# A change to a kernel

A Trainium2 kernel in raw Bass. Each change is traced through the code before it is run; then its result is given, and at the end why.

## The inputs

From the reference program:

~~~python
kernel_name = 'mk_xattn_ffn_d1_seqx_r8_c86f24'
~~~

The reference program's inputs, by name, type and shape:

~~~text
x: float32 [16, 128, 256]
ctx_1024: float32 [16, 128, 128]
fside_BxSx2_0: float32 [16, 128, 2]
L0_xattn_Wq: float32 [256, 256]
L0_xattn_Wkv: float32 [128, 512]
L0_xattn_Wout: float32 [256, 256]
L0_xattn_bout: float32 [256]
L0_ffn_gate_w: float32 [256, 8]
L0_ffn_gate_b: float32 [8]
L0_ffn_w1: float32 [8, 256, 1024]
L0_ffn_b1: float32 [8, 1024]
L0_ffn_w2: float32 [8, 1024, 256]
L0_ffn_b2: float32 [8, 256]
~~~

## The kernel

This version passes the check below. Parts that the changes do not touch are left out, as marked.

~~~python
from contextlib import ExitStack
import math
import numpy as np
import concourse.bass as bass
from concourse import mybir
F32 = mybir.dt.float32
F16 = mybir.dt.float16
I32 = mybir.dt.int32
ALU = mybir.AluOpType
ACT = mybir.ActivationFunctionType
AX = mybir.AxisListType
P = 128
B = 16
D = 256
DC = D // P
CD = 128
H = 32
HD = D // H
SLOT = 32
ROWT = P // SLOT
HG = H // ROWT
UNITS = 8
UH = H // UNITS
VW = SLOT
HALF = UNITS // 2
NPB = 2
E = 8
F = 1024
FC = F // P
EPS = 1e-5
QS = 64.0
XS = 64.0
WS = 256.0
MROW = 3 * HD
EXP_SCALE = 1.0 / (QS * QS * math.sqrt(HD))
# ... lines 36 to 41 stand in the diff
def rsqrt(eng, var, y, t, ti, done, base):
    n = [0]
    def chain(ins):
        n[0] += 1
        ins.then_inc(done, 1)
        eng.wait_ge(done, base + n[0])
    chain(eng.tensor_scalar(t[:, 0], var, EPS, None, ALU.add))
    chain(eng.tensor_copy(t[:, 1], t[:, 0].bitcast(I32)))
    chain(eng.tensor_scalar(ti, t[:, 1], -0.5, RSQRT_MAGIC, ALU.mult, ALU.add))
    guess = ti.bitcast(F32)
    for i in range(3):
        y_in = guess if i == 0 else y
        chain(eng.tensor_tensor(t[:, 1], y_in, y_in, ALU.mult))
        chain(eng.tensor_tensor(t[:, 2], t[:, 1], t[:, 0], ALU.mult))
        chain(eng.tensor_scalar(t[:, 2], t[:, 2], -0.5, 1.5, ALU.mult, ALU.add))
        chain(eng.tensor_tensor(y, y_in, t[:, 2], ALU.mult))
def build(nc, x, ctx_in, pos, wq, wkv, wout, bout, gate_w, gate_b, w1, b1, w2, b2, out):
    with ExitStack() as ctx:
        def sb(name, shape, dt):
            return ctx.enter_context(nc.sbuf_tensor(name, shape, dt))
        x1 = sb("x1", [P, B * D], F32)
        logits = sb("logits", [P, B, E], F32)
        w1h = sb("w1h", [P, E * DC * F], F16)
        w1l = sb("w1l", [P, E * DC * F], F16)
        w2h = sb("w2h", [P, E * FC * D], F16)
        w2l = sb("w2l", [P, E * FC * D], F16)
        ident = sb("ident", [P, P], F32)
        ident16 = sb("ident16", [P, P], F16)
        x2_dram = nc.dram_tensor("x2_dram", (B * P, 2 * D), F16, kind="Internal").ap()
        y_dram = nc.dram_tensor("y_dram", (2 * B * P + TILES * P, D), F32, kind="Internal").ap()
        attention(nc, x, ctx_in, pos, wq, wkv, wout, bout, gate_w, gate_b, w1, w2,
                  x1, logits, w1h, w1l, w2h, w2l, ident, ident16, x2_dram)
        experts(nc, b1, b2, out, x1, logits, w1h, w1l, w2h, w2l, ident, ident16, x2_dram, y_dram)
def attention(nc, x, ctx_in, pos, wq, wkv, wout, bout, gate_w, gate_b, w1, w2,
              x1, logits, w1h, w1l, w2h, w2l, ident, ident16, x2_dram):
    w1_chunks = w1.rearrange("e (k p) f -> (e k) p f", p=P)
    w2_chunks = w2.rearrange("e (h c p) d -> (e h) p c d", p=P, h=2)
    with ExitStack() as ctx:
        def sb(name, shape, dt):
            return ctx.enter_context(nc.sbuf_tensor(name, shape, dt))
# ... lines 82 to 85 left out
        wq_sb = sb("wq_sb", [P, DC, D], F32)
        wkv_sb = sb("wkv_sb", [P, 2 * D], F32)
        wout_sb = sb("wout_sb", [P, DC, D], F32)
        bout_bc = sb("bout_bc", [P, D], F32)
        gw_sb = sb("gw_sb", [P, DC, E], F32)
        gb_bc = sb("gb_bc", [P, E], F32)
        pos_sb = sb("pos_sb", [P, B, 2], F32)
        cos8 = sb("cos8", [P, B * HD], F32)
        sin8 = sb("sin8", [P, B * HD], F32)
        bn1 = sb("bn1", [P, 6], F32)
        mv1 = sb("mv1", [P, B * 2], F32)
        rs1 = sb("rs1", [P, B], F32)
        nt1 = sb("nt1", [P, 3, B], F32)
        nt1i = sb("nt1i", [P, B], I32)
        bn2 = sb("bn2", [P, 6], F32)
# ... lines 101 to 107 stand in the diff
        xT = sb("xT", [P, 3, P], F32)
        qk = sb("qk", [P, 2, D], F32)
        qkc = sb("qkc", [P, 2, D], F32)
        qks = sb("qks", [P, 2, D], F32)
        qx = [sb(f"qx{i}", [P, H, SLOT], F16) for i in range(2)]
        kx = sb("kx", [P, H, SLOT], F16)
        qT = [sb(f"qT{i}", [P, HG, P], F16) for i in range(2)]
        kT = [sb(f"kT{i}", [P, HG, P], F16) for i in range(2)]
# ... lines 116 to 120 left out
        attn = sb("attn", [P, D], F32)
        turned = sb("turned", [P, DC, P], F32)
        x1b = sb("x1b", [P, D], F32)
        x2f = sb("x2f", [P, D], F32)
        x2 = sb("x2", [P, 2, 2 * D], F16)
        w1_stage = sb("w1_stage", [P, F], F32)
        w2_stage = sb("w2_stage", [P, F], F32)
        ang, turns, turns_i, sincos = [o_sb[0][:, i * P:(i + 1) * P].rearrange("p (k n) -> p k n", k=2) for i in range(4)]
        turns_i = turns_i.bitcast(I32)
        s_bank = [bank(f"s_bank{i}", [P, 512], F32) for i in range(2)]
        t_bank = [bank(f"t_bank{i}", [P, 512], F32) for i in range(2)]
        o_bank = bank("o_bank", [P, HALF * P], F32)
# ... lines 133 to 155 stand in the diff
            return 8 * b + (16 if par == 0 else 8)
        def run_steps(eng, step):
            for s in range(-1, 2):
                step(s, s % 2)
            with eng.Fori(1, B // 2 - 1) as pair:
                step(2 * pair, 0)
# ... lines 162 to 164 left out
        def has(b):
            return not isinstance(b, int) or 0 <= b < B
        def peeled(s):
            return isinstance(s, int)
        block = ctx.enter_context(nc.Block())
        @block.sync
        def _(sp):
            sp.dma_start(pos_sb[:], pos.rearrange("b p c -> p b c")).then_inc(pos_loaded, 16)
            sp.dma_start(x1[:, :].rearrange("p (b d) -> p b d", b=B),
                         x.rearrange("b p d -> p b d")).then_inc(x_loaded, 16)
            sp.dma_start(wq_sb[:], wq.rearrange("(c p) n -> p c n", p=P)).then_inc(small_loaded, 16)
            sp.dma_start(wkv_sb[:], wkv).then_inc(small_loaded, 16)
            wout_heads = wout.rearrange("(a i j d) n -> a j i d n", a=2, i=UH, d=HD)
            for u in range(UNITS):
                sp.dma_start(wout_sb[(u % HALF) * SLOT:(u % HALF + 1) * SLOT, u // HALF, :],
                             wout_heads[u % 2, u // 2]).then_inc(small_loaded, 16)
            sp.dma_start(gw_sb[:], gate_w.rearrange("(c p) n -> p c n", p=P)).then_inc(small_loaded, 16)
            sp.dma_start(bout_bc[:], bout.rearrange("(a d) -> a d", a=1).to_broadcast([P, D])).then_inc(small_loaded, 16)
            sp.dma_start(gb_bc[:], gate_b.rearrange("(a d) -> a d", a=1).to_broadcast([P, E])).then_inc(small_loaded, 16)
            def step(s, par):
                if has(s + 2):
                    if not peeled(s) or s >= 0:
                        sp.wait_ge(pe_xT, count(s, 1))
                    sp.dma_start(ctx_sb[:, par, :], ctx_in[s + 2] if peeled(s) else ctx_in[bass.ds(s + 2, 1)].rearrange("a p c -> (a p) c")).then_inc(ctx_loaded[par], 16)
                if has(s + 1):
                    if has(s):
                        sp.wait_ge(act_w, count(s, 2))
                        sp.wait_ge(pool_w, count(s, 2))
                    c = s + 1
                    one = w1_chunks[c] if peeled(s) else w1_chunks[bass.ds(c, 1)].rearrange("a p f -> (a p) f")
                    two = w2_chunks[c] if peeled(s) else w2_chunks[bass.ds(c, 1)].rearrange("a p c d -> (a p) c d")
                    sp.dma_start(w1_stage[:], one).then_inc(w1_loaded, 16)
                    sp.dma_start(w2_stage[:].rearrange("p (c d) -> p c d", d=D), two).then_inc(w2_loaded, 16)
                b = s - 2
                if has(b):
                    sp.wait_ge(pool_x2lo, count(b, 1))
                    sp.dma_start(x2_dram[bass.ds(b * P, P), :], x2[:, par, :]).then_inc(x2_stored[par], 16)
            sp.dma_start(ctx_sb[:, 0, :], ctx_in[0]).then_inc(ctx_loaded[0], 16)
            run_steps(sp, step)
            for i in range(2):
                sp.wait_ge(x2_stored[i], 16 * (B // 2))
        @block.gpsimd
        def _(pool):
            pool.memset(ident[:], 0.0).then_inc(setup_p, 1)
            pool.wait_ge(setup_p, 1)
            pool.affine_select(out=ident[:], in_=ident[:], compare_op=ALU.not_equal, fill=1.0, base=0,
                               pattern=[[-1, P]], channel_multiplier=1).then_inc(setup_p, 1)
            pool.wait_ge(setup_p, 2)
            pool.tensor_copy(ident16[:], ident[:]).then_inc(consts_ready, 1)
            pool.memset(qx[0][:], 0.0)
            pool.memset(qx[1][:], 0.0)
# ... lines 216 to 219 left out
            pool.memset(kx[:, :, MROW], QS).then_inc(slots_ready, 1)
            def alone():
                pool.wait_ge(consts_ready, 1)
            def add_bias(b):
                pool.wait_ge(dve_xhat, count(b, 1))
                alone()
                xb = x1[:, bass.ds(b * D, D)]
                pool.tensor_tensor(xb, xb, bout_bc[:], ALU.add).then_inc(pool_xb, 1)
            def step(s, par):
                b = s + 1
                if has(b):
                    pool.wait_ge(act_qk, count(b, 1))
                    if peeled(b) and b == 0:
                        pool.wait_ge(tables_ready, 1)
                    if not peeled(b) or b >= 1:
                        pool.wait_ge(act_hi, count(b - 1, 1))
                    for i in range(2):
                        src = qk[:, i, :].rearrange("p (h d) -> p h d", d=HD)
                        for dst, table in ((qkc, cos8), (qks, sin8)):
                            tab = table[:, bass.ds(b * HD, HD)].rearrange("p (a d) -> p a d", a=1).to_broadcast([P, H, HD])
                            pool.tensor_tensor(dst[:, i, :].rearrange("p (h d) -> p h d", d=HD), src, tab,
                                               ALU.mult).then_inc(pool_mul, 1)
                    pool.wait_ge(pool_mul, count(b, 4))
                    pairs_c = qkc[:].rearrange("p i (n e) -> p (i n) e", e=2)
# ... lines 244 to 254 stand in the diff
                    q4 = qx[1 - par][:].rearrange("p h (k d) -> p h k d", d=HD)
                    k4 = kx[:].rearrange("p h (k d) -> p h k d", d=HD)
                    pool.tensor_tensor(q4[:, :, 2, :], qkc[:, 0, :].rearrange("p (h d) -> p h d", d=HD), q4[:, :, 0, :],
# ... lines 258 to 263 stand in the diff
                    pool.tensor_tensor(w1l[:, bass.ds(s * F, F)], w1_stage[:], w1h[:, bass.ds(s * F, F)],
                                       ALU.subtract).then_inc(pool_w, 1)
                    pool.wait_ge(act_w, count(s, 2))
                    alone()
                    pool.tensor_tensor(w2l[:, bass.ds(s * F, F)], w2_stage[:], w2h[:, bass.ds(s * F, F)],
                                       ALU.subtract).then_inc(pool_w, 1)
                if has(s + 2):
                    add_bias(s + 2)
            pool.wait_ge(small_loaded, 16 * (5 + UNITS))
# ... lines 273 to 275 left out
        def _(act):
            act.wait_ge(setup_v, 12)
            act.activation(sincos[:], ang[:], ACT.Sin).then_inc(setup_a, 1)
            def exp_unit(b, u):
                act.wait_ge(pe_st, count(b, UNITS, u + 1))
                if not peeled(b) or b * UNITS + u >= NPB:
                    act.wait_ge(pe_av, count(b, UNITS, u + 1 - NPB))
                act.activation(probs[u % NPB][:], t_bank[u % 2][:], ACT.Exp, scale=EXP_SCALE).then_inc(act_exp, 1)
            def split_weights(s, k):
                stage, hi, ready = ((w1_stage, w1h, 1), (w2_stage, w2h, 2))[k]
                act.wait_ge(dve_ws, count(s, 2, ready))
                act.copy(hi[:, bass.ds(s * F, F)], stage[:]).then_inc(act_w, 1)
            def step(s, par):
                b = s + 1
                def values(k):
                    act.wait_ge(pe_av, count(s - 1, UNITS, (k + 1) * HALF))
                    if not peeled(s - 1) or s - 1 >= 1:
                        act.wait_ge(pe_oT, count(s - 2, 2, k + 1))
                    act.copy(o_sb[k][:], o_bank[:]).then_inc(act_o, 1)
                for u in range(UNITS):
# ... lines 296 to 299 left out
                    if u == 0 and has(b):
                        act.wait_ge(pe_xT, count(b, 1))
                        if not peeled(b) or b >= 1:
                            act.wait_ge(pe_v, count(b - 1, 1))
                        act.copy(xT[:], m0[:, 0:3 * P].rearrange("p (c t) -> p c t", c=3)).then_inc(act_xT, 1)
                    if u == 0 and has(s - 2):
                        c = s - 2
                        act.wait_ge(pe_attnT, count(c, 1))
# ... lines 308 to 332 stand in the diff
                        if not peeled(b) or b >= 1:
                            act.wait_ge(pe_tk, count(b - 1, 1))
                        if not peeled(b) or b >= 2:
                            act.wait_ge(pe_tq2, count(b - 2, 1))
                        q4 = qx[1 - par][:].rearrange("p h (k d) -> p h k d", d=HD)
                        k4 = kx[:].rearrange("p h (k d) -> p h k d", d=HD)
                        qr = qkc[:, 0, :].rearrange("p (h a d) -> p h a d", a=1, d=HD).to_broadcast([P, H, 2, HD])
# ... lines 340 to 345 stand in the diff
                    act.wait_ge(pe_v, count(b, 1))
                    if not peeled(b) or b >= 2:
# ... lines 348 to 356 stand in the diff
            n = [0]
            def chain(ins):
                n[0] += 1
                ins.then_inc(setup_v, 1)
                dve.wait_ge(setup_v, n[0])
            dve.wait_ge(pos_loaded, 16)
# ... lines 363 to 366 left out
            chain(dve.tensor_scalar(ang[:, 1, :], ang[:, 0, :], math.pi / 2, None, ALU.add))
            chain(dve.tensor_scalar(turns_i[:], ang[:], 1.0 / TWO_PI, None, ALU.mult))
            chain(dve.tensor_copy(turns[:], turns_i[:]))
            chain(dve.scalar_tensor_tensor(ang[:], turns[:], -TWO_PI, ang[:], ALU.mult, ALU.add))
            for sign, cmp in ((-1.0, ALU.is_gt), (1.0, ALU.is_lt)):
                chain(dve.tensor_scalar(turns[:], ang[:], -sign * math.pi, sign * TWO_PI, cmp, ALU.mult))
                chain(dve.tensor_tensor(ang[:], ang[:], turns[:], ALU.add))
            chain(dve.tensor_scalar(ang[:], ang[:], math.pi, -math.pi, ALU.min, ALU.max))
            dve.wait_ge(x_loaded, 16)
            for b in range(B):
                chain(dve.bn_stats(bn1[:], x1[:, b * D:(b + 1) * D]))
# ... lines 378 to 380 left out
            rsqrt(dve, var1, rs1[:], nt1, nt1i[:], setup_v, base)
            n[0] = base + RSQRT_OPS
            dve.wait_ge(setup_a, 1)
            c2 = cos8[:].rearrange("p (n e) -> p n e", e=2)
            s2 = sin8[:].rearrange("p (n e) -> p n e", e=2)
            dve.tensor_scalar(c2[:, :, 0], sincos[:, 1, :], QS, None, ALU.mult)
            dve.tensor_scalar(c2[:, :, 1], sincos[:, 1, :], QS, None, ALU.mult)
            dve.tensor_scalar(s2[:, :, 0], sincos[:, 0, :], QS, None, ALU.mult)
            dve.tensor_scalar(s2[:, :, 1], sincos[:, 0, :], -QS, None, ALU.mult).then_inc(tables_ready, 1)
# ... lines 390 to 395 stand in the diff
            mx_units = mx[:].rearrange("p (k g j) -> p k g j", k=2, j=ROWT)
            def divide(b, k):
                oT = m2[:].rearrange("p (n c) -> p n c", c=VW)
                dve.wait_ge(pe_oT, count(b, 2, k + 1))
                dve.reciprocal(recip[:], oT[:, :, HD]).then_inc(dve_rec, 1)
                dve.wait_ge(dve_rec, count(b, 2, k + 1))
                if k == 0 and (not peeled(b) or b >= 1):
                    dve.wait_ge(pe_attnT, count(b - 1, 1))
                dve.tensor_tensor(attn[:, k * P:(k + 1) * P].rearrange("p (n d) -> p n d", d=HD), oT[:, :, 0:HD],
                                  recip[:].rearrange("p (n a) -> p n a", a=1).to_broadcast([P, HALF * UH, HD]),
                                  ALU.mult).then_inc(dve_norm, 1)
            def step(s, par):
                for u in range(UNITS):
                    if has(s):
                        dve.wait_ge(pe_s, count(s, UNITS, u + 1))
                        if u == 0 and (not peeled(s) or s >= 1):
                            dve.wait_ge(dve_m, count(s - 1, 1))
# ... lines 413 to 433 stand in the diff
                        dve.tensor_scalar(mv2[:, 0:1], st2[:, 0:1], 0.5, None, ALU.mult)
                        dve.scalar_tensor_tensor(st2[:, 3:4], st2[:, 2:3], 0.25, st2[:, 2:3], ALU.mult, ALU.mult).then_inc(dve_stats, 1)
                        dve.wait_ge(dve_stats, count(b, 3, 2))
                        dve.scalar_tensor_tensor(mv2[:, 1:2], st2[:, 1:2], 1.0 / D, st2[:, 3:4], ALU.mult, ALU.add).then_inc(dve_stats, 1)
# ... lines 438 to 470 stand in the diff
            run_steps(dve, step)
        @block.tensor
        def _(pe):
            pe.wait_ge(consts_ready, 1)
            pe.wait_ge(small_loaded, 16 * (5 + UNITS))
            def pack_T(dst, src, done):
                for g in range(HG):
                    last = pe.transpose(dst[:, g * P:(g + 1) * P],
                                        src[:, g * ROWT:(g + 1) * ROWT, :].rearrange("p h d -> p (h d)"), ident16[:])
                last.then_inc(done, 1)
            def av(b, par, u):
                pe.wait_ge(act_exp, count(b, UNITS, u + 1))
                if u == 0:
                    pe.wait_ge(act_v, count(b, 1))
                if u % HALF == 0:
                    k = u // HALF
                    if not peeled(b) or b >= 1 or k == 1:
                        pe.wait_ge(act_o, count(b, 2, k))
                for i in range(UH):
                    h = ((u % 2) * UH + i) * ROWT + u // 2
                    last = pe.matmul(o_bank[SLOT * i:SLOT * (i + 1), (u % HALF) * P:(u % HALF + 1) * P],
                                     v[par][:, h, :], probs[u % NPB][:, i * P:(i + 1) * P], start=True, stop=True)
                last.then_inc(pe_av, 1)
            def turn_values(b, k):
                pe.wait_ge(act_o, count(b, 2, k + 1))
                for n in range(HALF):
                    last = pe.transpose(m2[:, n * P:(n + 1) * P], o_sb[k][:, n * P:(n + 1) * P], ident[:])
                last.then_inc(pe_oT, 1)
            def scores(out_bank, stat, mov, rows, u, done):
                j = u // 2
                for i in range(UH):
                    g = (u % 2) * UH + i
# ... lines 503 to 517 stand in the diff
                            pe.wait_ge(dve_tq2, count(b, 1))
                        if not peeled(b) or b * UNITS + u >= 2:
                            pe.wait_ge(act_exp, count(b, UNITS, u - 1))
# ... lines 521 to 613 stand in the diff
    with ExitStack() as ctx:
        def sb(name, shape, dt):
            return ctx.enter_context(nc.sbuf_tensor(name, shape, dt))
        def bank(name, shape, dt):
            return ctx.enter_context(nc.psum_tensor(name, shape, dt))
        def sem(name):
# ... lines 620 to 624 left out
        iota_i = sb("iota_i", [P, P], I32)
        iota_f = sb("iota_f", [P, P], F32)
        mark_i = sb("mark_i", [P, B], I32)
        marks = sb("marks", [P, 2, B], F32)
        pad_i = sb("pad_i", [P, TILES], I32)
# ... lines 630 to 647 left out
        slot_i = sb("slot_i", [P, 2, B], I32)
        place_i = sb("place_i", [P, 2, B], I32)
        place = sb("place", [P, 2, B], F32)
        tile_of = sb("tile_of", [P, 2, B], F32)
        tile_hot = sb("tile_hot", [P, 2, B, TILES], F16)
# ... lines 653 to 685 left out
        sems = {n: sem("e_" + n) for n in names}
        (consts, ranks_in, loaded, shifted, exp_ready, routed, ranks_ready, tile_eq_ready, b1_ready,
         tile_hot_ready, place_hot_ready, marks_in, ids_ready, pe_b1, table_ready, pool_hot, pool_tokens, pool_rows,
         pe_x, pe_h, pe_y, dve_x, dve_hi, dve_lo, dve_y, act_h, combined, stored) = [sems[n] for n in names]
# ... lines 690 to 697 left out
        def run_tiles(eng, step, engine=None, table=None, most=0):
# ... lines 699 to 720 left out
        def _(sp):
            sp.dma_start(b1_rows[:], b1.rearrange("e (c p) -> (e c) p", p=P)).then_inc(loaded, 16)
            sp.dma_start(b2_bc[:], b2.rearrange("(a e) d -> a (e d)", a=1).to_broadcast([P, E * D])).then_inc(loaded, 16)
# ... lines 724 to 732 left out
        def _(pool):
# ... lines 734 to 749 left out
            def column(dst, ids, i, done):
                pool.wait_ge(consts, CONSTS)
                pool.tensor_copy(dst[:], ids[:, bass.ds(i, 1)]).then_inc(done, 1)
# ... lines 753 to 756 left out
            def step(i, par, _):
                if within(i + 3):
# ... lines 759 to 763 left out
                    pool.indirect_dma_start(out=xg[tp][:], out_offset=None, in_=x2_dram,
                                            in_offset=bass.IndirectOffsetOnAxis(ap=tile_tokens[tp][:], axis=0)).then_inc(x_gathered[tp], 16)
# ... lines 766 to 774 left out
        def _(act):
# ... lines 776 to 779 left out
            def step(i, par, at):
# ... lines 781 to 783 left out
                for k in range(2):
# ... lines 785 to 787 left out
                    for c in range(4):
                        f = 4 * k + c
                        last = act.activation(h[1 - par][:, f * P:(f + 1) * P], h_bank[2 * (1 - par) + k][:, c * P:(c + 1) * P],
                                              ACT.Gelu_apprx_tanh, bias=b1T[:, bass.ds(at[1] + f, 1)], scale=1.0 / (XS * WS))
                    last.then_inc(act_h, 1)
            run_tiles(act, step, mybir.EngineType.Activation, b1_at, (E - 1) * FC)
            for b in range(B):
                act.wait_ge(combined, b + 1)
                act.dma_start(out[b], x1[:, b * D:(b + 1) * D]).then_inc(stored, 16)
            act.wait_ge(stored, 16 * B)
        @block.vector
        def _(dve):
            n = [0]
            def chain(ins):
                n[0] += 1
                ins.then_inc(routed, 1)
                dve.wait_ge(routed, n[0])
            full = [P, B, E]
            chain(dve.tensor_reduce(top[:], logits[:], AX.X, ALU.max))
            dve.tensor_tensor(prob[:], logits[:], bc(top[:], full, 2), ALU.subtract).then_inc(shifted, 1)
# ... lines 808 to 822 left out
            dve.tensor_tensor(chosen[:], first[:], second[:], ALU.add).then_inc(ranks_in, 1)
# ... lines 824 to 891 left out
            dve.wait_ge(loaded, 32)
            dve.wait_ge(table_ready, 3)
            def step(i, par, at):
                def split(t, tp, k):
                    half = slice(k * 512, (k + 1) * 512)
                    dve.wait_ge(act_h, count(t, 2, k + 1))
                    if k == 0 and (not isinstance(t, int) or t >= 2):
                        dve.wait_ge(pe_y, t - 1)
                    dve.tensor_scalar(hh[tp][:, half], h[tp][:, half], XS, None, ALU.mult).then_inc(dve_hi, 1)
                    dve.wait_ge(dve_hi, count(t, 2, k + 1))
                    dve.scalar_tensor_tensor(hl[tp][:, half], h[tp][:, half], XS, hh[tp][:, half],
                                             ALU.mult, ALU.subtract).then_inc(dve_lo, 1)
# ... lines 904 to 913 left out
                if within(i):
# ... lines 915 to 917 left out
                    dve.scalar_tensor_tensor(y[par][:], y_bank[par][:, 0:D], 1.0 / (XS * WS), b2_bc[:, bass.ds(at[0], D)],
                                             ALU.mult, ALU.add).then_inc(dve_y, 1)
            run_tiles(dve, step, mybir.EngineType.DVE, b2_at, (E - 1) * D)
            for b in range(B):
                q, j = divmod(b, QB)
                xb = x1[:, b * D:(b + 1) * D]
# ... lines 924 to 926 left out
                dve.scalar_tensor_tensor(xb, yq[q % 2][:, 1, j], weight[1][:, b:b + 1], xb, ALU.mult, ALU.add).then_inc(combined, 1)
        @block.tensor
        def _(pe):
            pe.wait_ge(loaded, 32)
            pe.transpose(h_bank[0][:, 0:E * FC], b1_rows[:], ident[0:E * FC, 0:E * FC]).then_inc(pe_b1, 1)
# ... lines 932 to 936 left out
            for k in range(2):
                pe.wait_ge(tile_hot_ready, k + 1)
                for b in range(B):
                    pe.wait_ge(place_hot_ready, k * B + b + 1)
                    last = pe.matmul(y_bank[1][:, 0:TILES], place_hot[:, k, b, :], tile_hot[:, k, b, :],
                                     start=(k == 0 and b == 0), stop=(k == 1 and b == B - 1))
            last.then_inc(marks_in, 1)
# ... lines 944 to 946 left out
            def step(i, par, at):
# ... lines 948 to 950 left out
                for f in range(FC):
                    k, c = divmod(f, 4)
                    if within(t):
# ... lines 954 to 956 left out
                        for m, (w, x, d) in enumerate(terms):
                            last = pe.matmul(h_bank[2 * tp + k][:, c * P:(c + 1) * P],
                                             w[:, bass.ds(at[1] + (d * F + f * P), P)], xgT[tp][:, x + d, :],
                                             start=(m == 0), stop=(m == len(terms) - 1))
                        if c == 3:
                            last.then_inc(pe_h, 1)
                    if f == 3 and within(i + 2):
# ... lines 964 to 966 left out
                        for n in range(2 * DC):
                            last = pe.transpose(x_bank[:, n * P:(n + 1) * P], xg[par][:, n * P:(n + 1) * P], ident16[:])
                        last.then_inc(pe_x, 1)
                    if within(i):
# ... lines 971 to 974 left out
                        for m, (a, w) in enumerate(((hh, w2h), (hl, w2h), (hh, w2l))):
                            last = pe.matmul(y_bank[par][:, 0:D], a[par][:, f * P:(f + 1) * P],
                                             w[:, bass.ds(at[0] + f * D, D)],
                                             start=(f == 0 and m == 0), stop=(f == FC - 1 and m == 2))
                if within(i):
                    last.then_inc(pe_y, 1)
# ... lines 981 to 1002 left out
~~~

## The check

Each version is built for the chip and then run in the instruction-level simulator with its race detector on. The run must end, and the outputs must be finite and agree with the reference within bounds. A version can fail by a data race, a semaphore race, a deadlock, NaN or inf, wrong values, a read of memory that it has not written, or a refusal by the build. The simulator fills memory that was never written with NaN and refuses most reads of bytes that still belong to an earlier tile.

## Change 1, to the kernel above

~~~diff
--- before.py
+++ after.py
@@ -36,6 +36,7 @@
 TWO_PI = 2.0 * math.pi
 TILES = 2 * B + E - 1
 RSQRT_OPS = 15
+CHAIN2 = 11
 RSQRT_MAGIC = float(0x5F3759DF)
 def count(b, per, k=None):
     return b * per + (per if k is None else k)
@@ -101,7 +102,7 @@
         st2 = sb("st2", [P, 4], F32)
         mv2 = sb("mv2", [P, 2], F32)
         rs2 = sb("rs2", [P, 1], F32)
-        nt2 = sb("nt2", [P, 3, 1], F32)
+        nt2 = sb("nt2", [P, 3], F32)
         nt2i = sb("nt2i", [P, 1], I32)
         ctx_sb = sb("ctx_sb", [P, 2, CD], F32)
         xhat = sb("xhat", [P, D], F32)
@@ -133,23 +134,21 @@
         m0 = bank("m0", [P, 512], F32)
         m1 = bank("m1", [P, 512], F32)
         m2 = bank("m2", [P, 512], F32)
+        m0_16 = m0[:, :].bitcast(F16)
         m1_16 = m1[:, :].bitcast(F16)
-        m2_16 = m2[:, :].bitcast(F16)
         names = """consts_ready setup_v setup_a setup_p x_loaded pos_loaded small_loaded
         w1_loaded w2_loaded tables_ready slots_ready
         pe_xT pe_qk pe_v pe_tk pe_tq1 pe_tq2 pe_s pe_st pe_av pe_oT pe_attnT pe_out pe_x2T pe_gate
-        act_xT act_qk act_v act_hi act_exp act_o act_attnT act_x2hi act_x2T act_w
-        dve_ws dve_max dve_m dve_tk dve_tq1 dve_tq2 dve_rec dve_norm dve_x1 dve_bn dve_stats dve_gate
-        dve_xhat pool_xb pool_mul pool_rope pool_lo dve_chain dve_x2 pool_x2lo pool_w
-        stored""".split()
+        act_xT act_qk act_v act_tk act_x1 act_hi act_exp act_o act_attnT act_x2hi act_x2T act_w
+        dve_ws dve_max dve_m dve_tq1 dve_tq2 dve_rec dve_norm dve_x1 dve_bn dve_stats dve_gate
+        dve_xhat pool_xb pool_mul pool_rope pool_lo dve_chain dve_x2 pool_x2lo pool_w""".split()
         sems = {n: sem(n) for n in names}
         (consts_ready, setup_v, setup_a, setup_p, x_loaded, pos_loaded, small_loaded,
          w1_loaded, w2_loaded, tables_ready, slots_ready,
          pe_xT, pe_qk, pe_v, pe_tk, pe_tq1, pe_tq2, pe_s, pe_st, pe_av, pe_oT, pe_attnT, pe_out, pe_x2T, pe_gate,
-         act_xT, act_qk, act_v, act_hi, act_exp, act_o, act_attnT, act_x2hi, act_x2T, act_w,
-         dve_ws, dve_max, dve_m, dve_tk, dve_tq1, dve_tq2, dve_rec, dve_norm, dve_x1, dve_bn, dve_stats, dve_gate,
-         dve_xhat, pool_xb, pool_mul, pool_rope, pool_lo, dve_chain, dve_x2, pool_x2lo, pool_w,
-         stored) = [sems[n] for n in names]
+         act_xT, act_qk, act_v, act_tk, act_x1, act_hi, act_exp, act_o, act_attnT, act_x2hi, act_x2T, act_w,
+         dve_ws, dve_max, dve_m, dve_tq1, dve_tq2, dve_rec, dve_norm, dve_x1, dve_bn, dve_stats, dve_gate,
+         dve_xhat, pool_xb, pool_mul, pool_rope, pool_lo, dve_chain, dve_x2, pool_x2lo, pool_w) = [sems[n] for n in names]
         ctx_loaded = [sem(f"ctx_loaded{i}") for i in range(2)]
         x2_stored = [sem(f"x2_stored{i}") for i in range(2)]
         def paired(b, par):
@@ -244,11 +243,6 @@
                     pairs_s = qks[:].rearrange("p i (n e) -> p (i n) e", e=2)
                     pool.tensor_tensor(pairs_c[:, :, 0], pairs_c[:, :, 0], pairs_s[:, :, 1], ALU.add)
                     pool.tensor_tensor(pairs_c[:, :, 1], pairs_c[:, :, 1], pairs_s[:, :, 0], ALU.add).then_inc(pool_rope, 1)
-                b = s - 2
-                if has(b):
-                    pool.wait_ge(act_x2hi, count(b, 1))
-                    pool.tensor_tensor(x2[:, par, D:2 * D], x2f[:], x2[:, par, 0:D],
-                                       ALU.subtract).then_inc(pool_x2lo, 1)
                 b = s + 1
                 if has(b):
                     pool.wait_ge(act_hi, count(b, 1))
@@ -258,6 +252,11 @@
                                        ALU.subtract)
                     pool.tensor_tensor(k4[:, :, 1, :], qkc[:, 1, :].rearrange("p (h d) -> p h d", d=HD), k4[:, :, 0, :],
                                        ALU.subtract).then_inc(pool_lo, 1)
+                b = s - 2
+                if has(b):
+                    pool.wait_ge(act_x2hi, count(b, 1))
+                    pool.tensor_tensor(x2[:, par, D:2 * D], x2f[:], x2[:, par, 0:D],
+                                       ALU.subtract).then_inc(pool_x2lo, 1)
                 if has(s):
                     pool.wait_ge(act_w, count(s, 2, 1))
                     alone()
@@ -308,25 +307,16 @@
                         if not peeled(c) or c >= 1:
                             act.wait_ge(pe_gate, count(c - 1, 1))
                         act.copy(turned[:], m2[:, 0:D].rearrange("p (c t) -> p c t", c=DC)).then_inc(act_attnT, 1)
-                    if u == 1 and has(s):
-                        split_weights(s, 0)
-                    if u == 3 and has(b):
+                    if u == 1 and has(b):
                         act.wait_ge(pe_qk, count(b, 1))
                         if not peeled(b) or b >= 1:
                             act.wait_ge(pool_mul, count(b - 1, 4))
                         act.copy(qk[:], m1[:].rearrange("p (i d) -> p i d", i=2)).then_inc(act_qk, 1)
-                    if u == 5 and has(s - 2):
+                    if u == 3 and has(s - 2):
                         c = s - 2
-                        act.wait_ge(dve_x2, count(c, 1))
-                        if not peeled(c) or c >= 2:
-                            act.wait_ge(x2_stored[par], paired(c - 2, par))
-                        act.copy(x2[:, par, 0:D], x2f[:]).then_inc(act_x2hi, 1)
-                    if u == 6 and has(s - 2):
-                        c = s - 2
-                        act.wait_ge(pe_x2T, count(c, 1))
-                        act.wait_ge(pe_out, count(c, 1))
-                        act.mul(turned[:], m0[:, 0:D].rearrange("p (c t) -> p c t", c=DC), 1.0 / XS).then_inc(act_x2T, 1)
-                    if u == 6 and has(b):
+                        act.wait_ge(dve_x1, count(c, 1))
+                        act.copy(x1[:, bass.ds(c * D, D)], x1b[:]).then_inc(act_x1, 1)
+                    if u == 5 and has(b):
                         act.wait_ge(pool_rope, count(b, 1))
                         if peeled(b) and b == 0:
                             act.wait_ge(slots_ready, 1)
@@ -340,6 +330,19 @@
                         kr = qkc[:, 1, :].rearrange("p (h a d) -> p h a d", a=1, d=HD).to_broadcast([P, H, 2, HD])
                         act.copy(q4[:, :, 0:2, :], qr)
                         act.copy(k4[:, :, 0:4:2, :], kr).then_inc(act_hi, 1)
+                    if u == 5 and has(s - 2):
+                        c = s - 2
+                        act.wait_ge(dve_x2, count(c, 1))
+                        if not peeled(c) or c >= 2:
+                            act.wait_ge(x2_stored[par], paired(c - 2, par))
+                        act.copy(x2[:, par, 0:D], x2f[:]).then_inc(act_x2hi, 1)
+                    if u == 6 and has(s - 2):
+                        c = s - 2
+                        act.wait_ge(pe_x2T, count(c, 1))
+                        act.wait_ge(pe_out, count(c, 1))
+                        act.mul(turned[:], m0[:, 0:D].rearrange("p (c t) -> p c t", c=DC), 1.0 / XS).then_inc(act_x2T, 1)
+                    if u in (6, 7) and has(s):
+                        split_weights(s, u - 6)
                 if has(s - 1):
                     values(1)
                 if has(b):
@@ -348,9 +351,11 @@
                         act.wait_ge(pe_av, count(b - 2, UNITS))
                     if peeled(b) and b == 0:
                         act.wait_ge(slots_ready, 1)
-                    act.copy(v[1 - par][:, :, 0:HD], m0[:, 0:D].rearrange("p (h d) -> p h d", d=HD)).then_inc(act_v, 1)
-                if has(s):
-                    split_weights(s, 1)
+                    act.copy(v[1 - par][:, :, 0:HD], m1[:, 0:D].rearrange("p (h d) -> p h d", d=HD)).then_inc(act_v, 1)
+                    act.wait_ge(pe_tk, count(b, 1))
+                    if not peeled(b) or b >= 2:
+                        act.wait_ge(pe_st, count(b - 2, UNITS))
+                    act.copy(kT[1 - par][:], m1_16.rearrange("p (g t) -> p g t", g=HG)).then_inc(act_tk, 1)
             run_steps(act, step)
         @block.vector
         def _(dve):
@@ -390,6 +395,23 @@
             def normalize(b):
                 dve.tensor_scalar(xhat[:], x1[:, bass.ds(b * D, D)], mv1[:, bass.ds(b * 2, 1)], rs1[:, bass.ds(b, 1)],
                                   ALU.subtract, ALU.mult).then_inc(dve_xhat, 1)
+            def scaled_rsqrt(b):
+                steps = [0]
+                def chain(ins):
+                    steps[0] += 1
+                    ins.then_inc(dve_chain, 1)
+                    dve.wait_ge(dve_chain, count(b, CHAIN2, steps[0]))
+                var, a, p = nt2[:, 0:1], nt2[:, 1:2], nt2[:, 2:3]
+                chain(dve.tensor_scalar(var, mv2[:, 1:2], EPS, None, ALU.add))
+                chain(dve.tensor_copy(a, var.bitcast(I32)))
+                chain(dve.tensor_scalar(nt2i[:], a, -0.5, RSQRT_MAGIC, ALU.mult, ALU.add))
+                y = nt2i[:].bitcast(F32)
+                for last in (False, True):
+                    chain(dve.tensor_scalar(a, var, y, y, ALU.mult, ALU.mult))
+                    chain(dve.tensor_scalar(p, a, 3.0 / 8, -10.0 / 8, ALU.mult, ALU.add))
+                    chain(dve.tensor_scalar(p, p, a, 15.0 / 8, ALU.mult, ALU.add))
+                    chain(dve.tensor_scalar(rs2[:], p, y, XS if last else 1.0, ALU.mult, ALU.mult))
+                    y = rs2[:]
             def evacuate(dst, src, ready, done, b):
                 dve.wait_ge(ready, count(b, 1))
                 dve.tensor_copy(dst[:], src.rearrange("p (g t) -> p g t", g=HG)).then_inc(done, 1)
@@ -413,21 +435,16 @@
                         dve.tensor_reduce(mx_units[:, u % 2, :, u // 2],
                                           s_bank[u % 2][:].rearrange("p (h k) -> p h k", k=P),
                                           AX.X, ALU.max).then_inc(dve_max, 1)
-                    if u == 0 and has(s):
-                        for stage, loaded in ((w1_stage, w1_loaded), (w2_stage, w2_loaded)):
-                            dve.wait_ge(loaded, count(s, 16))
-                            dve.tensor_scalar(stage[:], stage[:], WS, None, ALU.mult).then_inc(dve_ws, 1)
                     if u == 2 and has(s - 2):
                         b = s - 2
-                        xb = x1[:, bass.ds(b * D, D)]
                         dve.wait_ge(pe_out, count(b, 1))
                         dve.wait_ge(pool_xb, count(b, 1))
-                        dve.tensor_tensor(xb, m1[:, 0:D], xb, ALU.add).then_inc(dve_x1, 1)
+                        if not peeled(b) or b >= 1:
+                            dve.wait_ge(act_x1, count(b - 1, 1))
+                        dve.tensor_tensor(x1b[:], m2[:, D:2 * D], x1[:, bass.ds(b * D, D)], ALU.add).then_inc(dve_x1, 1)
                         dve.wait_ge(dve_x1, count(b, 1))
-                        dve.tensor_scalar(x1b[:], xb, 1.0, None, ALU.mult).then_inc(dve_bn, 1)
-                        dve.wait_ge(dve_bn, count(b, 2, 1))
                         dve.bn_stats(bn2[:], x1b[:]).then_inc(dve_bn, 1)
-                        dve.wait_ge(dve_bn, count(b, 2))
+                        dve.wait_ge(dve_bn, count(b, 1))
                         dve.tensor_tensor(st2[:, 0:2], bn2[:, 1:3], bn2[:, 4:6], ALU.add)
                         dve.tensor_tensor(st2[:, 2:3], bn2[:, 1:2], bn2[:, 4:5], ALU.subtract).then_inc(dve_stats, 1)
                         dve.wait_ge(dve_stats, count(b, 3, 1))
@@ -438,33 +455,34 @@
                     if u == 3 and has(s - 2):
                         b = s - 2
                         dve.wait_ge(dve_stats, count(b, 3))
-                        rsqrt(dve, mv2[:, 1:2], rs2[:], nt2, nt2i[:], dve_chain, b * (RSQRT_OPS + 1))
-                        dve.tensor_scalar(nt2[:, 0], rs2[:], XS, None, ALU.mult).then_inc(dve_chain, 1)
-                        dve.wait_ge(dve_chain, count(b, RSQRT_OPS + 1))
+                        scaled_rsqrt(b)
                         if not peeled(b) or b >= 1:
                             dve.wait_ge(pe_x2T, count(b - 1, 1))
                             dve.wait_ge(pool_x2lo, count(b - 1, 1))
-                        dve.tensor_scalar(x2f[:], x1b[:], mv2[:, 0:1], nt2[:, 0],
+                        dve.tensor_scalar(x2f[:], x1b[:], mv2[:, 0:1], rs2[:],
                                           ALU.subtract, ALU.mult).then_inc(dve_x2, 1)
                     if u == 4 and has(s + 2):
                         dve.wait_ge(pe_xT, count(s + 1, 1))
                         normalize(s + 2)
-                    if u == 7 and has(s - 1):
-                        divide(s - 1, 0)
+                    if u in (5, 6) and has(s):
+                        stage, loaded = ((w1_stage, w1_loaded), (w2_stage, w2_loaded))[u - 5]
+                        dve.wait_ge(loaded, count(s, 16))
+                        dve.tensor_scalar(stage[:], stage[:], WS, None, ALU.mult).then_inc(dve_ws, 1)
                 if has(s):
                     dve.wait_ge(dve_max, count(s, UNITS))
                     dve.tensor_scalar(qx[par][:, :, MROW], mx[:], -1.0 / QS, None, ALU.mult).then_inc(dve_m, 1)
+                if has(s - 1):
+                    divide(s - 1, 0)
                 if has(s - 2):
                     b = s - 2
                     dve.wait_ge(pe_gate, count(b, 1))
-                    dve.tensor_tensor(logits[:, bass.ds(b, 1), :].rearrange("p a e -> p (a e)"), m1[:, 0:E], gb_bc[:], ALU.add).then_inc(dve_gate, 1)
+                    dve.tensor_tensor(logits[:, bass.ds(b, 1), :].rearrange("p a e -> p (a e)"), m1[:, D:D + E], gb_bc[:], ALU.add).then_inc(dve_gate, 1)
                 if has(s + 1):
                     if has(s - 1):
                         dve.wait_ge(pe_st, count(s - 1, UNITS))
-                    evacuate(qT[1 - par], m2_16, pe_tq1, dve_tq1, s + 1)
-                    evacuate(kT[1 - par], m1_16, pe_tk, dve_tk, s + 1)
+                    evacuate(qT[1 - par], m0_16, pe_tq1, dve_tq1, s + 1)
                 if has(s):
-                    evacuate(qT[par], m1_16, pe_tq2, dve_tq2, s)
+                    evacuate(qT[par], m0_16, pe_tq2, dve_tq2, s)
                 if has(s - 1):
                     divide(s - 1, 1)
             normalize(0)
@@ -503,15 +521,34 @@
                     last = pe.matmul(out_bank[:, i * P:(i + 1) * P], stat[SLOT * j:SLOT * j + rows, g, :],
                                      mov[SLOT * j:SLOT * j + rows, g, :], start=True, stop=True)
                 last.then_inc(done, 1)
+            def score_unit(s, par, u):
+                if u == 0:
+                    pe.wait_ge(dve_tq1, count(s, 1))
+                    pe.wait_ge(act_tk, count(s, 1))
+                if not peeled(s) or s * UNITS + u >= 2:
+                    pe.wait_ge(dve_max, count(s, UNITS, u - 1))
+                scores(s_bank[u % 2], qT[par], kT[par], MROW, u, pe_s)
             def step(s, par):
                 for u in range(UNITS):
-                    if has(s):
-                        if u == 0:
-                            pe.wait_ge(dve_tq1, count(s, 1))
-                            pe.wait_ge(dve_tk, count(s, 1))
-                        if not peeled(s) or s * UNITS + u >= 2:
-                            pe.wait_ge(dve_max, count(s, UNITS, u - 1))
-                        scores(s_bank[u % 2], qT[par], kT[par], MROW, u, pe_s)
+                    if u == 0 and has(s):
+                        score_unit(s, par, 0)
+                    if u == 0 and has(s - 2):
+                        b = s - 2
+                        pe.wait_ge(dve_norm, count(b, 2))
+                        for c in range(DC):
+                            last = pe.transpose(m2[:, c * P:(c + 1) * P], attn[:, c * P:(c + 1) * P], ident[:])
+                        last.then_inc(pe_attnT, 1)
+                    if u < UNITS - 1 and has(s):
+                        score_unit(s, par, u + 1)
+                    if u == 0 and has(s + 1):
+                        b = s + 1
+                        pe.wait_ge(dve_xhat, count(b, 1))
+                        pe.wait_ge(ctx_loaded[1 - par], paired(b, 1 - par))
+                        if has(s - 1):
+                            pe.wait_ge(dve_tq2, count(s - 1, 1))
+                        for c in range(DC):
+                            pe.transpose(m0[:, c * P:(c + 1) * P], xhat[:, c * P:(c + 1) * P], ident[:])
+                        pe.transpose(m0[:, DC * P:(DC + 1) * P], ctx_sb[:, 1 - par, :], ident[:]).then_inc(pe_xT, 1)
                     if has(s - 1):
                         b = s - 1
                         if u == 0:
@@ -521,93 +558,69 @@
                         scores(t_bank[u % 2], kT[1 - par], qT[1 - par], SLOT, u, pe_st)
                         if u >= 1:
                             av(b, 1 - par, u - 1)
-                    if u == 0 and has(s - 2):
-                        b = s - 2
-                        pe.wait_ge(dve_norm, count(b, 2))
-                        for c in range(DC):
-                            last = pe.transpose(m2[:, c * P:(c + 1) * P], attn[:, c * P:(c + 1) * P], ident[:])
-                        last.then_inc(pe_attnT, 1)
-                    if u == 0 and has(s + 1):
-                        b = s + 1
-                        pe.wait_ge(dve_xhat, count(b, 1))
-                        pe.wait_ge(ctx_loaded[1 - par], paired(b, 1 - par))
-                        if has(b - 1):
-                            pe.wait_ge(act_v, count(b - 1, 1))
-                        for c in range(DC):
-                            pe.transpose(m0[:, c * P:(c + 1) * P], xhat[:, c * P:(c + 1) * P], ident[:])
-                        pe.transpose(m0[:, DC * P:(DC + 1) * P], ctx_sb[:, 1 - par, :], ident[:]).then_inc(pe_xT, 1)
-                    if u == 1 and has(s - 2):
-                        b = s - 2
-                        pe.wait_ge(act_attnT, count(b, 1))
-                        if has(b + 1):
-                            pe.wait_ge(dve_tq2, count(b + 1, 1))
-                        else:
-                            pe.wait_ge(dve_gate, count(b - 1, 1))
-                        for c in range(DC):
-                            last = pe.matmul(m1[:, 0:D], turned[:, c, :], wout_sb[:, c, :], start=(c == 0), stop=(c == DC - 1))
-                        last.then_inc(pe_out, 1)
-                    if u == 3 and has(s + 1):
+                    if u == 1 and has(s + 1):
                         b = s + 1
                         pe.wait_ge(act_xT, count(b, 1))
-                        if has(s - 2):
-                            pe.wait_ge(dve_x1, count(s - 2, 1))
-                        elif has(s):
-                            pe.wait_ge(dve_tq2, count(s - 1, 1)) if has(s - 1) else pe.wait_ge(dve_tk, count(s, 1))
+                        if has(s):
+                            pe.wait_ge(act_tk, count(s, 1))
                         for c in range(DC):
                             pe.matmul(m1[:, 0:D], xT[:, c, :], wq_sb[:, c, :], start=(c == 0), stop=(c == DC - 1))
                         pe.matmul(m1[:, D:2 * D], xT[:, DC, :], wkv_sb[:, 0:D], start=True, stop=True).then_inc(pe_qk, 1)
-                    if u == 6 and has(s - 2):
+                    if u == 1 and has(s - 2):
+                        pe.wait_ge(act_attnT, count(s - 2, 1))
+                        for c in range(DC):
+                            last = pe.matmul(m2[:, D:2 * D], turned[:, c, :], wout_sb[:, c, :], start=(c == 0), stop=(c == DC - 1))
+                        last.then_inc(pe_out, 1)
+                    if u == 3 and has(s + 1):
+                        pe.wait_ge(act_qk, count(s + 1, 1))
+                        pe.matmul(m1[:, 0:D], xT[:, DC, :], wkv_sb[:, D:2 * D], start=True, stop=True).then_inc(pe_v, 1)
+                    if u == 5 and has(s - 2):
                         b = s - 2
                         pe.wait_ge(dve_x2, count(b, 1))
                         if has(s + 1):
                             pe.wait_ge(act_xT, count(s + 1, 1))
+                        elif has(s - 1):
+                            pe.wait_ge(dve_tq2, count(s - 1, 1))
                         for c in range(DC):
                             last = pe.transpose(m0[:, c * P:(c + 1) * P], x2f[:, c * P:(c + 1) * P], ident[:])
                         last.then_inc(pe_x2T, 1)
                     if u == 6 and has(s - 1):
                         if has(s - 2):
                             pe.wait_ge(act_attnT, count(s - 2, 1))
-                        if has(s):
-                            pe.wait_ge(dve_tq1, count(s, 1))
+                            pe.wait_ge(dve_x1, count(s - 2, 1))
                         turn_values(s - 1, 0)
                     if u == 7 and has(s - 2):
                         b = s - 2
                         pe.wait_ge(act_x2T, count(b, 1))
                         if has(s + 1):
                             pe.wait_ge(act_qk, count(s + 1, 1))
+                        if not peeled(b) or b >= 1:
+                            pe.wait_ge(dve_gate, count(b - 1, 1))
                         for c in range(DC):
-                            last = pe.matmul(m1[:, 0:E], turned[:, c, :], gw_sb[:, c, :], start=(c == 0), stop=(c == DC - 1))
+                            last = pe.matmul(m1[:, D:D + E], turned[:, c, :], gw_sb[:, c, :], start=(c == 0), stop=(c == DC - 1))
                         last.then_inc(pe_gate, 1)
-                    if u == 7 and has(s + 1):
-                        b = s + 1
-                        pe.wait_ge(act_xT, count(b, 1))
-                        if has(s - 2):
-                            pe.wait_ge(act_x2T, count(s - 2, 1))
-                        pe.matmul(m0[:, 0:D], xT[:, DC, :], wkv_sb[:, D:2 * D], start=True, stop=True).then_inc(pe_v, 1)
                 if has(s - 1):
                     av(s - 1, 1 - par, UNITS - 1)
                 if has(s + 1):
-                    b = s + 1
-                    pe.wait_ge(pool_lo, count(b, 1))
-                    if has(s - 1):
-                        pe.wait_ge(dve_norm, count(s - 1, 2, 1))
-                    pack_T(m2_16, qx[1 - par], pe_tq1)
-                    pe.wait_ge(act_qk, count(b, 1))
+                    pe.wait_ge(pool_lo, count(s + 1, 1))
+                    if has(s - 2):
+                        pe.wait_ge(act_x2T, count(s - 2, 1))
+                    else:
+                        pe.wait_ge(act_xT, count(s + 1, 1))
+                    pack_T(m0_16, qx[1 - par], pe_tq1)
+                    pe.wait_ge(act_v, count(s + 1, 1))
                     if has(s - 2):
                         pe.wait_ge(dve_gate, count(s - 2, 1))
                     pack_T(m1_16, kx, pe_tk)
                 if has(s):
                     pe.wait_ge(dve_m, count(s, 1))
                     if has(s + 1):
-                        pe.wait_ge(dve_tk, count(s + 1, 1))
+                        pe.wait_ge(dve_tq1, count(s + 1, 1))
                     elif has(s - 2):
-                        pe.wait_ge(dve_gate, count(s - 2, 1))
-                    pack_T(m1_16, qx[par], pe_tq2)
+                        pe.wait_ge(act_x2T, count(s - 2, 1))
+                    pack_T(m0_16, qx[par], pe_tq2)
                 if has(s - 1):
-                    if has(s + 1):
-                        pe.wait_ge(dve_tq1, count(s + 1, 1))
-                    else:
-                        pe.wait_ge(dve_norm, count(s - 1, 2, 1))
+                    pe.wait_ge(dve_norm, count(s - 1, 2, 1))
                     turn_values(s - 1, 1)
             run_steps(pe, step)
 def experts(nc, b1, b2, out, x1, logits, w1h, w1l, w2h, w2l, ident, ident16, x2_dram, y_dram):
~~~

### Trace

**Step 1. Hunks in diff order.**
- CHAIN2 = 11. nt2 becomes [P, 3]. The m2_16 view goes and m0_16 arrives. Semaphores dve_tk and stored go; act_tk and act_x1 arrive.
- Pool: the x2lo block moves behind the lo block.
- ACT: qk copy at u=1, new x1 copy at u=3, hi copies and x2hi at u=5, x2T at u=6, weight splits at u=6 and 7. V is read from m1, and kT is evacuated from m1_16 by ACT.
- DVE: scaled_rsqrt; x1b comes from m2[:, D:2D]; ws moves to u=5, 6; divide(s-1, 0) moves to the end; gate is read from m1[:, D:D+E]; tq1 and tq2 are read from m0.
- PE: scores run one unit ahead, and projections, transposes and gate are rearranged over m0, m1, m2.

**Step 2. Names and shapes.** No printed line of `attention` uses dve_tk, stored or m2_16 afterwards. The passing tuple lists act_tk and act_x1 in the same positions as `names`. m0_16 has 1024 fp16 columns, equal to HG*P = 1024, so one bank holds it. SBUF does not grow.

**Step 3. Is the rsqrt right?** The chain has 3 + 2*4 = 11 increments, matching CHAIN2. With a = var*y*y, the lines give p = 3a/8 - 10/8, then p*a + 15/8, then p*y. That is the third-order inverse square root step. A seed error near 3.5% becomes about 1e-4, then negligible. XS enters only in the last trip, and x2f now multiplies by rs2. The pointer pairs (y, y) are fp32, one dtype as the Trainium skill's Vector scalar rule asks. Each producer is waited on before its use as a scalar, which that skill requires even on one engine. The second trip reads and writes rs2 inside one one-element instruction, same position.

**Step 4. m0.**
- s=-1: xT(0), ACT copies it, `pe.wait_ge(act_xT, count(s + 1, 1))`, then tq1(0).
- s=0: score_unit waited on dve_tq1(0) before xT(1) overwrites m0. At the end tq1(1) waits act_xT(1), and tq2(0) waits dve_tq1(1).
- s=5: xT(6) waits dve_tq2(4); x2T(3) waits act_xT(6); tq1(6) waits act_x2T(3); tq2(5) waits dve_tq1(6).
- s=15: x2T(13) waits dve_tq2(14); tq2(15) waits act_x2T(13).
- s=16: x2T(14) waits dve_tq2(15). s=17: x2T(15) has no m0 wait, but gate(14) already waited on act_x2T(14).

The bank is handed over each time.

**Step 5. m1.** At s=5: qk(6) waits act_tk(5), and tk(5) itself had waited on dve_gate(2). V(6) waits act_qk(6). Gate(3) waits act_x2T(3), act_qk(6), dve_gate(2), and writes columns 256..263 while V lies in 0..255. Its start flag clears bits, not V's data. tk(6) waits act_v(6) and dve_gate(3).
Could the gate matmul run while ACT reads V? ACT first runs values(1), which waits `pe_av, count(s - 1, UNITS, (k + 1) * HALF)`, all eight units. av unit 7 follows gate on PE, and matmuls complete in program order. So V's read follows gate's write. At s=15, score_unit waited on act_tk(15) before gate(13).

**Step 6. Two readers of m1.** DVE reads gate columns after pe_gate, and ACT reads V after pe_av. Is one ordered with the other? No printed line orders them. The two footprints are disjoint and both are reads, so values are not at risk in the data sense. The Trainium skill's PSUM page says ScalarE and VectorE reads of one bank and quadrant at once do collide on the chip. Whether the check's detector counts a read pair is not shown. This stays open as a risk at s=2 and later.

**Step 7. m2.** At s=5, attnT(3) waits dve_norm of both halves of 3. out(3) waits act_attnT(3) and writes columns 256..511. DVE reads them at dve_x1(3). turn_values(4, 0) waits act_attnT(3) and dve_x1(3), then divide(4, 0) frees the bank, and `pe.wait_ge(dve_norm, count(s - 1, 2, 1))` guards turn_values(4, 1). ACT's attnT read ends before out begins, so no collision arises here. At s=1 the bank is fresh.

**Step 8. SBUF handovers.**
- x1b: DVE writes after act_x1(b-1); ACT reads after dve_x1(b). The x1 slot is written by pool, read by DVE after pool_xb(b), then written by ACT after dve_x1(b).
- kT[1-par] at s=5 is kT[0] for b=6. It waits pe_st(4, 8), the last user, and the earlier scores of 4 precede on PE. Scores(6) wait act_tk(6).
- turned: attnT waits pe_gate(c-1), x2T waits pe_out(c).
- xT: the next copy waits pe_v(b-1), and V is now the last user at u=3.
- x2f: a rewrite waits pe_x2T(b-1) and pool_x2lo(b-1), and the latter follows act_x2hi.
- rs2: its rewrite at b follows pe_out(b), which on PE follows x2T(b-1), which waited on dve_x2(b-1).
- w stages: sync reloads after act_w and pool_w of s; DVE scales, then ACT, then pool read.

**Step 9. Does a cycle appear at s=5?** PE u=0 to 1 needs exp 0, xT and attnT copies, all early on ACT. ACT u=1 needs pe_qk, which PE issues at u=1 after st(1). DVE u=2 needs pe_out, also PE u=1. DVE u=3's write of x2f waits on other engines only for products of step 4: pe_x2T(2), pool_x2lo(2). PE u=5 needs dve_x2(3) and scores ahead need unit 4's max, which stands before DVE's u=4 wait on pe_xT(6), long done. ACT u=5 needs pool_rope(6), fed by act_qk(6); pool then does lo, then x2lo after act_x2hi. PE u=7 gate needs act_x2T at ACT u=6, placed before the splits. Splits need dve_ws from DVE u=5, 6, whose scores 6 and 7 PE has issued.
At the end DVE runs m, divide(4, 0), gate, tq1, tq2, divide(4, 1); PE runs av 7, tq1, tk, tq2, turn 1. divide(4, 0) needs pe_oT from PE u=6; tk needs act_v, reached by ACT after av 7. No cycle. The placement of exp_unit and values(0) in the step is left out of the print and unchanged.

**Step 10. Edges.** At s=-1 neither score_unit nor gate runs; ACT's kT wait is skipped for b=0 and 1. At s=17 only b=15's tail runs: attnT waits dve_norm(15, 2), out waits act_attnT(15), gate waits dve_gate(14). Semaphore counts stay monotone.

**Step 11. Weighing.** No certain fault emerged. The riskiest new sharing is V and gate in m1: the write side is closed by values(1)'s wait on pe_av, while the unordered ACT and DVE reads of that bank remain a possible bank conflict report. The forecast is a pass, with a data race as the main alternative.

Verdict before the run: it passes the check (chance of passing: 76 in 100).

### Result

The version failed with a data race.

~~~text
PsumBankConflict: PSUM bank conflict (core 0): Activation READ(m1) and the earlier DVE READ(m1) both use PSUM bank 6, partitions 0-31, and nothing orders them: the earlier instruction is DVE instruction #131 and engine Activation is only synchronized with DVE instructions through #126.
Prior Instruction I-1270 : DVE TensorTensor out=[dt.float32@logits_set:R[DVE_tmp_1275][[128, 128], [1, 8]]] in=[dt.float32@m1_set+256:[[512, 128], [1, 8]], dt.float32@gb_bc_set:[[8, 128], [1, 8]]] op=AluOpType.add  update:S[dve_gate]++1
Current Instruction I-625 : ACT TensorCopy wait:S[pe_av]>=R[Activation_tmp_607] out=[dt.float32@v1_set:[[1024, 128], [32, 32], [1, 8]]] in=[dt.float32@m1_set:[[512, 128], [1, 256]]]  update:S[act_v]++1
~~~

## Trying a fix

Step 6 found this fault: DVE #131 is the gate read of `m1+256`, and Activation I-625, after `pe_av`, reads V from the same bank 6 knowing DVE only through #126. `act` needs a `dve_gate` wait before its V copy; `pack_T(m1_16, kx, pe_tk)` already needs both reads.

~~~diff
--- before.py
+++ after.py
@@ -352,4 +352,6 @@
                     if peeled(b) and b == 0:
                         act.wait_ge(slots_ready, 1)
+                    if has(s - 2):
+                        act.wait_ge(dve_gate, count(s - 2, 1))
                     act.copy(v[1 - par][:, :, 0:HD], m1[:, 0:D].rearrange("p (h d) -> p h d", d=HD)).then_inc(act_v, 1)
                     act.wait_ge(pe_tk, count(b, 1))
~~~

The new wait orders V(s+1) after gate(s-2). Gate(s-1) comes after `pe_tk`, which waits on `act_v`, so the opposite pair is ordered too. DVE reaches the gate through `divide(s - 1, 0)`, which needs `values(0)` and PE unit 6; the gate needs `act_x2T`. Activation issues both before this wait, so no cycle appears. The other handovers of m0 and m2 read closed. A later fault may still be hidden, because the stop came early. Chance of passing: 84 in 100.

The patched version passed the check.

The run confirms that a `dve_gate` wait before ACT's V copy satisfies the check; the patched version was not run on a chip. It cures the fault, and it orders more than the pair: the V copy now also waits for DVE's `MROW` write and `divide(s - 1, 0)`. A DVE wait on `act_v` before the gate read would order the pair too. The forecast's `values(0)` call stands in left-out lines; `av` unit 4's `act_o` wait implies its place.

## Why change 1 failed

The rule that decides the case is on the Trainium skill's PSUM page: two engines that access one bank and 32-partition quadrant need an order between them, reads against reads and disjoint columns included. Before the change V was read from m0 and the gate from m1. ACT's remaining read of m1, the qk copy, ended before the gate matmul through its wait on `act_qk`.

A chip is exposed too: by the same page, when the two reads overlap they raise error 1004 and mostly return wrong data. That harm was not run.

The trace in hindsight. Step 6 reached the exact pair: "No printed line orders them." It then made one bad move.

It said values were not at risk because the footprints are disjoint and both accesses are reads. The PSUM page it cited says colliding readers mostly get wrong data, and that disjoint columns of one bank still collide. It left open whether the detector counts a read pair. Nothing printed before the run settled that, and the run shows that it does.

Step 11 turned this into "a possible bank conflict report" and forecast a pass, where the order that step 6 found missing called for a fail.

Step 5 showed correctly that the gate's write precedes ACT's V read, since av unit 7 follows the gate. That order between PE and ACT says nothing about DVE's read. The patched version orders ACT's V read after DVE's gate read. The count of 11 in step 3 and the m0 handovers in step 4 hold.

To carry over. When a change packs two results into one PSUM bank, list every engine that accesses it and require an order, by a direct wait or through other waits, between accesses of any two of them on the same quadrants, even for reads of disjoint columns.
